# A change to a kernel

A Trainium2 kernel in raw Bass. Each change is traced through the code before it is run; then its result is given, and at the end why.

## The inputs

From the reference program:

~~~python
kernel_name = 'mk_flamingo_gated_d2_seqx_r4_b92ee8'
~~~

The reference program's inputs, by name, type and shape:

~~~text
x: float32 [16, 112, 1024]
ctx_4096: float32 [16, 375, 1024]
g_xattn: float32 [2]
g_ffn: float32 [2]
L0_xattn_Wq: float32 [1536, 1024]
L0_xattn_Wk: float32 [384, 1024]
L0_xattn_Wv: float32 [384, 1024]
L0_xattn_Wo: float32 [1024, 1536]
L0_ffn_weight_scales: float32 [1024, 64]
L0_ffn_weight_q: int32 [1024, 1024]
L1_xattn_Wq: float32 [1024, 1024]
L1_xattn_bq: float32 [1024]
L1_xattn_Wk: float32 [1024, 1024]
L1_xattn_bk: float32 [1024]
L1_ffn_W: float32 [1024, 1024]
L1_ffn_b: float32 [1024]
L1_ffn_A: float32 [64, 1024]
L1_ffn_B: float32 [1024, 64]
L1_ffn_gate_w: float32 [4, 1024]
L1_ffn_gate_b: float32 [4]
~~~

## The kernel

This version passes the check below. Parts that the changes do not touch are left out, as marked.

~~~python
from contextlib import ExitStack
import concourse.bass as bass
from concourse import mybir
F32 = mybir.dt.float32
F16 = mybir.dt.float16
BF16 = mybir.dt.bfloat16
I32 = mybir.dt.int32
ALU = mybir.AluOpType
ACT = mybir.ActivationFunctionType
AX = mybir.AxisListType
P = 128
B, Q, D = 16, 112, 1024
S = 375
R = B * Q
TILES = R // P
KD = D // P
H, KV, HD = 16, 4, 96
G = H // KV
QW, KW = H * HD, KV * HD
WA = QW + 2 * KW
KO = QW // P
KO_EARLY = 7
# ... lines 23 to 30 stand in the diff
CH = [(0, 128), (128, 128), (256, 119)]
HALF = 512
RING = 4
EPS = 1e-5
WS = 64.0
MS = 16.0
PASSES = ((0, 0), (0, 1), (1, 0))
def wait(eng, sem, value):
    if isinstance(value, int) and value <= 0:
        return
    eng.wait_ge(sem, value)
# ... lines 42 to 49 left out
def inside(t, n):
    return not isinstance(t, int) or 0 <= t < n
def rows(t, size):
    return bass.ds(t * size, size)
def layernorm(sb, sem, name, neg_half):
# ... lines 55 to 74 left out
    def scaled(dve, out, x, n, t):
        dve.wait_ge(rstd_ready, t + 1)
        return dve.tensor_scalar(out, x, mean_var[0:n, 0:1], rstd[0:n, 0:1], ALU.subtract, ALU.mult)
    return measure, root, scaled
def build(nc, x, ctx_nat, ctx_t, gates, wa, wo, q4, sc4, wq1, wk1, bq1, bk1, w1, b1, wag, wb, gate_b, out):
    qk_s = nc.dram_tensor("qk_scratch", [2, HD, H + KV, R], F16).ap()
    v_s = nc.dram_tensor("v_scratch", [R, 2, KW], F16).ap()
    o_s = nc.dram_tensor("o_scratch", [2, QW, R], F16).ap()
# ... lines 83 to 85 left out
    with ExitStack() as whole:
        def alloc(scope):
            def sb(name, shape, dt):
                return scope.enter_context(nc.sbuf_tensor(name, shape, dt))
            def pb(name, shape, dt):
                return scope.enter_context(nc.psum_tensor(name, shape, dt))
            return sb, pb
# ... lines 93 to 101 left out
        sb, _ = alloc(whole)
        ident32 = sb("ident32", [P, P], F32)
        ident = sb("ident", [P, P], F16)
# ... lines 105 to 109 left out
        with ExitStack() as mid:
            sb, _ = alloc(mid)
# ... lines 112 to 115 left out
            mm = nc.tensor.matmul
            with ExitStack() as ab:
                sb, _ = alloc(ab)
                wkv_p = sb("wkv_p", [P, 2, KD, 2 * KW], F16)
                with ExitStack() as aw:
                    sb, _ = alloc(aw)
# ... lines 122 to 131 left out
                    with ExitStack() as st:
                        sb, pb = alloc(st)
# ... lines 134 to 167 left out
                        def in_raw(n):
                            cols, parts = pieces[n][3:]
                            at = raw[:, n % RING, 0:cols]
# ... lines 171 to 178 left out
                        def _(sp):
                            for n, (src, _, _, cols, _) in enumerate(pieces):
                                wait(sp, w_lo, n - RING + 1)
                                sp.dma_start(raw[:, n % RING, 0:cols], src).then_inc(loaded[n % RING], 16)
# ... lines 183 to 186 left out
                        def _(pool):
# ... lines 188 to 194 left out
                            pool.tensor_copy(ident[:, :], ident32[:, :]).then_inc(ident_cast, 1)
# ... lines 196 to 199 left out
                        def _(act):
                            act.dma_start(gate_in[:, :], gates.to_broadcast([P, 4])).then_inc(small_loaded, 16)
# ... lines 202 to 205 left out
                            def high(n):
                                act.wait_ge(loaded[n % RING], 16 * (n // RING + 1))
                                act.activation(pieces[n][1], in_raw(n), ACT.Copy, scale=WS).then_inc(w_hi, 1)
# ... lines 209 to 224 left out
                            act.activation(s0[:, :], m_ps[:, 4, 0:1], ACT.Copy).then_inc(b_read, 1)
                        @block.vector
                        def _(dve):
                            def low(n):
                                _, hi_part, dst = pieces[n][0:3]
                                dve.wait_ge(loaded[n % RING], 16 * (n // RING + 1))
                                dve.wait_ge(w_hi, n + 1)
                                dve.scalar_tensor_tensor(out=dst, in0=in_raw(n), scalar=WS, in1=hi_part,
                                                         op0=ALU.mult, op1=ALU.subtract).then_inc(w_lo, 1)
# ... lines 234 to 244 left out
                            for i in range(2):
                                for part, src in ((0, bqk_hi32), (1, bqk_lo32)):
                                    for k in range(KD):
                                        dve.tensor_scalar(bias_bc[:, i, part, k, :], ones[:, :], src[:, i, k:k + 1], None,
                                                          ALU.mult).then_inc(bias_ready, 1)
                            dve.wait_ge(tanh_ready, 1)
                            dve.tensor_scalar(tg_wo[:, :], tg[:, 0:1], 1.0 / WS, None, ALU.mult).then_inc(tanh_scaled, 1)
                            dve.tensor_scalar(tg_w1[:, :], tg[:, 3:4], 1.0 / WS, None, ALU.mult).then_inc(tanh_scaled, 1)
                            for i in range(2 * KD):
                                m, h = divmod(i, 2)
                                dve.wait_ge(m_hi, i + 1)
                                dve.scalar_tensor_tensor(out=Mt[:, 1, m, h * HALF:(h + 1) * HALF],
                                                         in0=m_ps[:, i % BANKS, :], scalar=MS / (WS * WS),
                                                         in1=Mt[:, 0, m, h * HALF:(h + 1) * HALF],
                                                         op0=ALU.mult, op1=ALU.subtract).then_inc(m_lo, 1)
# ... lines 260 to 266 left out
                        def _(pe):
# ... lines 268 to 314 left out
                    def split_high(act, p, n, k):
                        if k == 0:
                            act.wait_ge(raw_loaded, 16 * (n + 1))
                        act.activation(cT[:, p, 0, k, 0:S], ctx_raw[:, k, :], ACT.Copy).then_inc(split_hi, 1)
# ... lines 319 to 324 left out
                    with ExitStack() as st:
                        sb, pb = alloc(st)
# ... lines 327 to 355 left out
                        def _(sp):
# ... lines 357 to 363 left out
                            def slot(j, p, t):
# ... lines 365 to 368 left out
                                if inside(t + 2, TILES):
                                    sp.wait_ge(ytr_done, t + 1)
                                    sp.dma_start(xin[:, p, :], x[rows(t + 2, P), :]).then_inc(x_loaded[p], 16)
                                sp.wait_ge(lo, NC * (t + 1))
                                sp.dma_start(v_s[rows(t, P), :, :], val[:, p, :, :]).then_inc(v_stored[p], 16)
                            run_slots(sp, slot, TILES)
                        @block.gpsimd
                        def _(pool):
# ... lines 377 to 384 left out
                        def _(act):
                            def yT_high(p, t):
                                act.wait_ge(ytr_done, t + 1)
                                act.activation(yT[:, p, 0, :, :], tr.rearrange("p h (k r) -> p (h k) r", r=P),
                                               ACT.Copy).then_inc(yT_hi, 1)
                            yT_high(0, 0)
                            def chunk(j, p, t, c):
                                act.wait_ge(proj, NC * t + c + 1)
                                if c < HC:
                                    wait(act, htr, HC * t + c - 1)
                                    dst = nat[:, (p + c) % 2, 0, :]
                                else:
                                    wait(act, v_stored[p], 16 * j)
                                    dst = val[:, p, 0, :]
                                scale = (1.0 if c >= QW // KW else HD ** -0.5) / WS
                                act.activation(dst, pr[:, c % 3, 0:KW], ACT.Copy, scale=scale).then_inc(hi, 1)
                            def head_read(j, p, t, c):
                                if (p + c) % 2 == 0:
# ... lines 403 to 405 left out
                                    act.activation(heads[:, p, :, G * c:G * (c + 1), :],
                                                   ht[0:HD, 0, :].rearrange("d (l g r) -> d l g r", l=2, g=G),
                                                   ACT.Copy).then_inc(ht_read[0], 1)
                            def store_heads(j, p, t):
# ... lines 410 to 412 left out
                                for part in range(2):
                                    act.dma_start(qk_s[part, :, :, rows(t, P)], heads[:, p, part, :, :]).then_inc(qk_stored[p], 16)
                            def store_w4(j, p, t):
                                for n, k, h in pieces_of(j, p, t):
                                    act.wait_ge(codes_free, n + 1)
                                    act.dma_start(w4_s[:, rows(n, HALF)], w4_out[:, h, :]).then_inc(w4_stored[h], 16)
# ... lines 419 to 435 left out
                        def _(dve):
# ... lines 437 to 445 left out
                            def chunk(j, p, t, c):
# ... lines 447 to 449 left out
                                dve.scalar_tensor_tensor(out=both[:, 1, :], in0=pr[:, c % 3, 0:KW], scalar=scale,
                                                         in1=both[:, 0, :], op0=ALU.mult, op1=ALU.subtract).then_inc(lo, 1)
# ... lines 452 to 462 left out
                            def dequantize(n, k, h, part):
# ... lines 464 to 479 left out
                                if part == 5:
                                    wait(dve, w4_stored[h], 16 * k)
                                    dve.tensor_tensor(w4_out[:, h, :], mag[:, :], scale4[:, :], ALU.mult).then_inc(codes_free, 1)
# ... lines 483 to 499 left out
                        def _(pe):
# ... lines 501 to 506 left out
                            def project(j, p, t, c):
                                wait(pe, lo, NC * t + c - 2)
                                for n, (a, b) in enumerate(PASSES):
                                    for k in range(KD):
                                        last = mm(pr[:, c % 3, 0:KW], yT[:, p, a, k, :], weight(b, k, c),
                                                  start=(n == 0 and k == 0), stop=(n == 2 and k == KD - 1))
                                last.then_inc(proj, 1)
                            def head_transposes(j, p, t, c):
# ... lines 515 to 518 left out
                                for part in range(2):
                                    for g in range(G):
                                        at = slice((part * G + g) * P, (part * G + g + 1) * P)
                                        if c < QW // KW:
                                            last = pe.transpose(ht[0:HD, bank, at], nat[:, bank, part, g * HD:(g + 1) * HD], ident[:, :])
                                        elif g < G - 1:
                                            last = pe.transpose(ht[0:HD, bank, at], nat[:, bank, part, g * P:g * P + HD], ident[:, :])
                                        else:
                                            for i in range(G - 1):
                                                last = pe.transpose(ht[32 * i:32 * i + 32, bank, at],
                                                                    nat[:, bank, part, i * P + HD:(i + 1) * P], ident[:, :])
# ... lines 530 to 538 left out
                                    if c == 3 and inside(t + 1, TILES):
                                        y_transposes(1 - p, t + 1)
                            run_slots(pe, slot, TILES)
                    retire_semaphores()
                wo_early = mid.enter_context(nc.sbuf_tensor("wo_early", [P, 2, KO_EARLY, D], F16, side="right"))
                with ExitStack() as st:
# ... lines 545 to 565 stand in the diff
                    kv_done, kv_hi, kv_lo = sem("b_kv_done"), sem("b_kv_hi"), sem("b_kv_lo")
                    top_scored, topped = sem("b_top_scored"), sem("b_topped")
                    turned, turn_free = sem("b_turned"), sem("b_turn_free")
                    row_loaded = [sem(f"b_row_loaded{i}") for i in range(2)]
                    scored, exped, p_lo = sem("b_scored"), sem("b_exped"), sem("b_p_lo")
                    pv, summed, o_read = sem("b_pv"), sem("b_summed"), sem("b_o_read")
                    o_hi, o_lo = sem("b_o_hi"), sem("b_o_lo")
                    o_stored = [sem(f"b_o_stored{i}") for i in range(2)]
                    wo_loaded, wo_hi, wo_lo = sem("b_wo_loaded"), sem("b_wo_hi"), sem("b_wo_lo")
                    def wo_chunk(b, i, odd):
                        if not isinstance(b, int) or b < B - 2:
                            return None
                        n, r = divmod(STEPS * (b - (B - 2)) + i, 2)
                        return n if r == odd and n < KO_EARLY else None
                    KEYS = [(Q + a, n) for a, n in CH] + [(0, Q)]
# ... lines 581 to 599 stand in the diff
                        def load_qk(j, p, b):
                            wait(sp, exped, 2 * STEPS * (b - 1))
                            for part in range(2):
                                sp.dma_start(qT[0:HD, p, part, :, :], qk_s[part, :, 0:H, rows(b, Q)]).then_inc(qk_loaded[p], 16)
# ... lines 604 to 610 stand in the diff
                        def load_row(p, b, half):
                            sp.wait_ge(turn_free, rows_turn(b, half) + 1)
# ... lines 613 to 622 stand in the diff
                            sp.wait_ge(qk_stored[i], 32 * (TILES // 2))
                            sp.wait_ge(w4_stored[i], 16 * KD)
                        for n in range(2):
# ... lines 626 to 651 stand in the diff
                    def _(pool):
                        def split_piece(p, b, k):
                            if k == 0:
                                wait(pool, kv_done, 6 * (b - 1))
                            split_low(pool, p, b, k)
                        def prob_low(b, i):
                            n = STEPS * b + i
# ... lines 659 to 665 stand in the diff
                            pool.tensor_tensor(oo[:, g % 2, 1, :], o32[:, g % 2, :], oo[:, g % 2, 0, :],
                                               ALU.subtract).then_inc(o_lo, 1)
# ... lines 668 to 678 stand in the diff
                                    prob_low(b + 1, 0)
# ... lines 680 to 687 stand in the diff
                            if k == 0:
                                wait(act, kv_done, 6 * (b - 1))
                            split_high(act, p, b, k)
                        def block_high(p, b, k):
                            act.wait_ge(kv_done, 6 * b + k + 1)
                            if k < 3:
                                act.activation(kT[0:HD, p, 0, k, Q:SA], kv_ps[0:HD, k % 2, 0:S], ACT.Copy,
                                               scale=1.0 / WS).then_inc(kv_hi, 1)
                                act.activation(kT[32 * k:32 * k + 32, p, 0, 3, Q:SA], kv_ps[HD:P, k % 2, 0:S], ACT.Copy,
                                               scale=1.0 / WS).then_inc(kv_hi, 1)
                            else:
                                n = CH[k - 3][1]
                                act.activation(vv[0:n, p, k - 3, 0, :, 0:HD],
# ... lines 701 to 709 stand in the diff
                            m = KEYS[c][1]
# ... lines 711 to 727 stand in the diff
                            act.dma_start(wo_in[:, :], wo[:, n, :]).then_inc(wo_loaded, 16)
                        def wo_high(n):
                            act.wait_ge(wo_loaded, 16 * (n + 1))
# ... lines 731 to 739 stand in the diff
                                if i < STEPS - 1:
# ... lines 741 to 751 stand in the diff
                                    wo_load(wo_chunk(b, i, 0))
# ... lines 753 to 760 stand in the diff
                            dve.wait_ge(kv_hi, kv_count(b, k))
                            if k < 3:
                                dve.scalar_tensor_tensor(out=kT[0:HD, p, 1, k, Q:SA], in0=kv_ps[0:HD, k % 2, 0:S], scalar=1.0 / WS,
                                                         in1=kT[0:HD, p, 0, k, Q:SA], op0=ALU.mult, op1=ALU.subtract).then_inc(kv_lo, 1)
                                part = slice(32 * k, 32 * k + 32)
                                dve.scalar_tensor_tensor(out=kT[part, p, 1, 3, Q:SA], in0=kv_ps[HD:P, k % 2, 0:S], scalar=1.0 / WS,
                                                         in1=kT[part, p, 0, 3, Q:SA], op0=ALU.mult, op1=ALU.subtract).then_inc(kv_lo, 1)
                            else:
                                n = CH[k - 3][1]
                                dve.scalar_tensor_tensor(out=vv[0:n, p, k - 3, 1, :, 0:HD],
                                                         in0=kv_ps[0:n, k % 2, 0:KW].rearrange("s (g d) -> s g d", g=KV),
                                                         scalar=1.0 / WS, in1=vv[0:n, p, k - 3, 0, :, 0:HD],
                                                         op0=ALU.mult, op1=ALU.subtract).then_inc(kv_lo, 1)
                        def top(b, t):
                            dve.wait_ge(top_scored, H // 2 * b + t + 1)
                            dve.tensor_reduce(nmax[:, 2 * t:2 * t + 2], mx_ps[0:Q, :, 0:SA], AX.X, ALU.max,
# ... lines 777 to 800 stand in the diff
                        for t in range(4):
                            top(0, t)
                        block_low(0, 0, 4)
                        for t in range(4, 8):
                            top(0, t)
                        block_low(0, 0, 5)
                        def slot(j, p, b):
# ... lines 808 to 831 stand in the diff
                            k, r = divmod(m, BLOCK)
                            i, d = divmod(r, KD)
                            u, w = PASSES[i]
                            if m == 0:
                                pe.wait_ge(split_lo, KD * (b + 1))
                            if r == 0:
                                wait(pe, kv_lo, kv_count(b, k - 2) if k >= 2 else kv_count(b - 1, k + 4))
                            if k < 3:
                                last = mm(kv_ps[:, k % 2, 0:S], wkv_p[:, w, d, k * P:(k + 1) * P], cT[:, p, u, d, 0:S],
                                          start=(r == 0), stop=(r == BLOCK - 1))
                            else:
                                a, n = CH[k - 3]
                                last = mm(kv_ps[0:n, k % 2, 0:KW], cT[:, p, u, d, a:a + n], wkv_p[:, w, d, KW:2 * KW],
# ... lines 845 to 847 left out
                        def top_scores(j, p, b, t):
                            if t == 0:
                                pe.wait_ge(kv_hi, kv_count(b, 2))
                                pe.wait_ge(qk_loaded[p], 64 * (j + 1))
                            wait(pe, topped, H // 2 * b + t)
                            for i in range(2):
                                h = 2 * t + i
                                last = mm(mx_ps[0:Q, i, 0:SA], qT[0:HD, p, 0, h, :], kT[0:HD, p, 0, h // G, 0:SA],
                                          start=True, stop=True)
                            last.then_inc(top_scored, 1)
# ... lines 858 to 864 stand in the diff
                            g, c = divmod(i, 4)
                            a, m = KEYS[c]
                            if i == 0:
                                pe.wait_ge(kv_lo, kv_count(b, 2))
                                pe.wait_ge(ones_ready, 2)
                                pe.wait_ge(row_loaded[0], 16 * (b + 1))
                            if i == STEPS // 2:
                                pe.wait_ge(row_loaded[1], 16 * (b + 1))
                            wait(pe, exped, 2 * (n - 1))
                            for x, (u, w) in enumerate(PASSES):
                                e = HD + 1 if x == 0 else HD
# ... lines 876 to 940 stand in the diff
                xin = sb("c_x", [P, 2, D], F32)
                oT = sb("c_oT", [P, 2, 2, KO, P], F16)
                x1 = xin
                wo_late = sb("c_wo_late", [P, 2, KO - KO_EARLY, D], F16)
                w4 = sb("c_w4", [P, KD * D], BF16)
# ... lines 946 to 956 left out
                x_ps = pb("c_x_ps", [P, 2, HALF], F32)
                f_ps = pb("c_f_ps", [P, 2, HALF], F32)
                t_ps = pb("c_t_ps", [P, 2, HALF], F32)
                tr = pb("c_tr", [P, 2, 1024], F16)
# ... lines 961 to 982 left out
                def _(sp):
                    def load(j, p, t):
                        wait(sp, x1_ready, 2 * (t - 1))
                        for part in range(2):
                            sp.dma_start(oT[:, p, part, :, :], o_s[part, :, rows(t, P)].rearrange(
                                "(k p) r -> p k r", p=P)).then_inc(o_loaded[p], 16)
                        wait(sp, x2_ready, 2 * (t - 1))
                        sp.dma_start(xin[:, p, :], x[rows(t, P), :]).then_inc(x_loaded[p], 16)
# ... lines 991 to 996 left out
                    def slot(j, p, s):
                        if isinstance(s, int) and s == SLOTS - 2:
                            load_raw(sp, B, 0)
                        if inside(s, TILES) and inside(s + 1, TILES) and not (isinstance(s, int) and s == 0):
                            load(j + p, 1 - p, s + 1)
                        if inside(s - 1, TILES):
                            sp.wait_ge(x2_ready, 2 * s)
                            sp.wait_ge(qb_ready, s)
                            sp.dma_start(x2_s[rows(s - 1, P), 0:D + 1], x2[:, 1 - p, 0:D + 1]
# ... lines 1006 to 1011 left out
                def _(pool):
# ... lines 1013 to 1022 left out
                def _(act):
                    for k in range(KO - KO_EARLY):
                        act.wait_ge(w_loaded[k % 3], 16 * (k // 3 + 1))
                        act.activation(wo_late[:, 0, k, :], stage[k % 3][:, :], ACT.Copy, scale=WS).then_inc(w_hi, 1)
                    def slot(j, p, s):
                        if inside(s - 1, TILES):
                            act.wait_ge(y1tr, s)
                            act.activation(y1T[:, :], tr[:, 0, :].bitcast(BF16), ACT.Copy).then_inc(y1T_ready, 1)
                        if inside(s - 1, TILES):
                            for h in range(2):
                                act.wait_ge(f_done, 2 * (s - 1) + h + 1)
                                wait(act, x2_ready, 2 * (s - 2) + h + 1)
                                act.activation(f_b[:, h, :], f_ps[:, h, :], ACT.Copy).then_inc(f_read, 1)
                        if inside(s - 2, TILES):
                            act.wait_ge(ttr, s - 1)
                            wait(act, t_stored, 32 * (s - 2))
                            act.activation(tT[:, 0, :], tr32, ACT.Copy).then_inc(tT_hi, 1)
# ... lines 1040 to 1045 left out
                        if inside(s - 1, TILES):
                            act.wait_ge(y2tr, s)
                            act.activation(y2T[:, 0, :], tr32, ACT.Copy).then_inc(y2T_hi, 1)
# ... lines 1049 to 1053 left out
                def _(dve):
                    for k in range(KO - KO_EARLY):
                        dve.wait_ge(w_hi, k + 1)
                        dve.scalar_tensor_tensor(out=wo_late[:, 1, k, :], in0=stage[k % 3][:, :], scalar=WS,
                                                 in1=wo_late[:, 0, k, :], op0=ALU.mult, op1=ALU.subtract).then_inc(w_lo, 1)
                    def residual1(j, p, t, h):
# ... lines 1060 to 1063 left out
                        dve.scalar_tensor_tensor(out=x1[:, p, cols], in0=x_ps[:, h, :], scalar=tg_wo[:, :],
                                                 in1=xin[:, p, cols], op0=ALU.mult, op1=ALU.add).then_inc(x1_ready, 1)
                    def slot(j, p, s):
# ... lines 1067 to 1086 left out
                        if inside(s - 1, TILES):
                            dve.wait_ge(y2_ready, s)
                            dve.tensor_tensor_reduce(out=junk[:, :], in0=y2[:, :], in1=u_bc[:, :], scale=1.0, scalar=0.0,
                                                     op0=ALU.mult, op1=ALU.add, accum_out=qb[:, :]).then_inc(dotted, 1)
# ... lines 1091 to 1113 left out
                def _(pe):
                    def out_proj(j, p, t, h, first=0, end=KO):
# ... lines 1116 to 1119 left out
                        for k in range(first, end):
                            w, at = (wo_early, k) if k < KO_EARLY else (wo_late, k - KO_EARLY)
                            if isinstance(t, int) and t == 0 and k >= KO_EARLY:
                                pe.wait_ge(w_lo, at + 1)
# ... lines 1124 to 1128 left out
                    def turned(src, done):
# ... lines 1130 to 1177 left out
        with ExitStack() as st:
            sb, pb = alloc(st)
# ... lines 1180 to 1191 left out
            ex = sb("d_exp", [Q, S + 1], F32)
            pn = sb("d_prob", [Q, S + 1], F32)
            pp = sb("d_prob_p", [Q, 2, S + 1], F16)
            pT = sb("d_probT", [P, 2, 3, Q], F16)
# ... lines 1196 to 1206 left out
            s_ps = pb("d_s_ps", [P, HALF], F32)
# ... lines 1208 to 1218 left out
            scored, maxed, biased, exped = sem("d_scored"), sem("d_maxed"), sem("d_biased"), sem("d_exped")
            shifted = sem("d_shifted")
            inverted, normed, p_hi, p_lo = sem("d_inverted"), sem("d_normed"), sem("d_p_hi"), sem("d_p_lo")
# ... lines 1222 to 1235 left out
            def _(sp):
# ... lines 1237 to 1241 left out
                def load_rows(p, b):
                    wait(sp, x3_ready, 2 * (b - 1))
                    for part in range(2):
                        sp.dma_start(tT[:, p, part, :, :], t_s[part, :, :, rows(b, Q)]).then_inc(tx_loaded[p], 16)
                    sp.dma_start(x2[:, p, 0:D + 1], x2_s[rows(b, Q), 0:D + 1]).then_inc(tx_loaded[p], 16)
# ... lines 1247 to 1255 left out
                sp.dma_start(tg_b[:, :], b1.to_broadcast([P, D])).then_inc(small_loaded, 16)
                sp.dma_start(gate_bias[:, :], gate_b.to_broadcast([P, NG])).then_inc(small_loaded, 16)
# ... lines 1258 to 1261 left out
                def slot(j, p, s):
# ... lines 1263 to 1267 left out
                    if inside(s - 1, B):
                        sp.wait_ge(res_ready, 2 * s)
                        sp.dma_start(out[rows(s - 1, Q), :], res[:, 1 - p, :]).then_inc(stored[1 - p], 16)
# ... lines 1271 to 1274 left out
            def _(pool):
# ... lines 1276 to 1280 left out
                def slot(j, p, s):
                    if isinstance(s, int) and s == 0:
                        natural_low(0)
                    if inside(s, B):
                        pool.wait_ge(p_hi, s + 1)
                        wait(pool, ptr, s)
                        pool.tensor_tensor(pp[:, 1, 0:S], pn[:, 0:S], pp[:, 0, 0:S], ALU.subtract).then_inc(p_lo, 1)
# ... lines 1288 to 1296 left out
            def _(act):
                def natural_high(b):
                    act.wait_ge(cn_loaded, 48 * (b + 1))
                    wait(act, attended, 2 * b)
                    for c, (a, n) in enumerate(CH):
                        act.activation(cn[0:n, 0, c, :], cn_raw[0:n, c, :], ACT.Copy).then_inc(cn_hi, 1)
                def small_high():
                    act.wait_ge(small_loaded, 64)
                    act.activation(wag_p[:, 0, :, :], ag_in[:, :, :], ACT.Copy, scale=WS).then_inc(small_split, 1)
                    act.activation(wb_p[:, 0, :], b_in[:, :], ACT.Copy, scale=WS).then_inc(small_split, 1)
                def weight_high(k):
                    act.wait_ge(w_loaded[k % RING], 16 * (k // RING + 1))
                    act.activation(w1_p[:, 0, k, :], stage[:, k % RING, :], ACT.Copy, scale=WS).then_inc(w_hi, 1)
                def slot(j, p, s):
                    if inside(s - 1, B):
                        act.wait_ge(y3tr, s)
                        act.activation(y3T[:, 0, :, :].rearrange("p (h k) r -> p h k r", h=2), y3_ps,
                                       ACT.Copy).then_inc(y3T_hi, 1)
# ... lines 1315 to 1320 left out
                    if inside(s, B):
                        act.wait_ge(biased, s + 1)
                        wait(act, normed, s)
                        act.activation(ex[:, 0:S], s_ps[0:Q, 0:S], ACT.Exp, bias=sm[:, 2:3], scale=SCALE,
                                       accum_out=sm[:, 3:4]).then_inc(exped, 1)
# ... lines 1326 to 1328 left out
                    if inside(s - 1, B):
                        act.wait_ge(gate, GATE_STEPS * (s - 1) + 3)
                        act.activation(gp[:, :], gs[:, :], ACT.Exp, accum_out=sm[:, 12:13]).then_inc(gate_exp, 1)
                    if inside(s, B):
                        act.wait_ge(ptr, s + 1)
                        for c, (a, n) in enumerate(CH):
                            for part in range(2):
                                o = (part * 3 + c) * Q
                                act.activation(pT[0:n, part, c, :], tr[0:n, 0, o:o + Q], ACT.Copy).then_inc(pT_ready, 1)
# ... lines 1338 to 1352 left out
            def _(dve):
# ... lines 1354 to 1468 left out
            def _(pe):
# ... lines 1470 to 1584 left out
~~~

## The check

Each version is built for the chip and then run in the instruction-level simulator with its race detector on. The run must end, and the outputs must be finite and agree with the reference within bounds. A version can fail by a data race, a semaphore race, a deadlock, NaN or inf, wrong values, a read of memory that it has not written, or a refusal by the build. The simulator fills memory that was never written with NaN and refuses most reads of bytes that still belong to an earlier tile.

## Change 1, to the kernel above

~~~diff
--- before.py
+++ after.py
@@ -23,8 +23,6 @@
 SA = S + Q
 STEPS = 16
 SPLIT_AT = 7
-VW = HD + 2
-OC = G * HD // P
 LR = 64
 NG = 4
 RANKS = (8, 16, 32, 64)
@@ -545,21 +543,20 @@
                     sb, pb = alloc(st)
                     wo_in = sb("b_wo_in", [P, D], F32)
                     kT = sb("b_kT", [HD + 1, 2, 2, KV, SA + 1], F16)
-                    vv = sb("b_v", [P, 2, 4, 2, KV, VW], F16)
+                    vv = sb("b_v", [P, 2, 4, 2, KV, P], F16)
                     qT = sb("b_qT", [HD + 1, 2, 2, H, Q], F16)
                     nmax = sb("b_nmax", [Q, H], F16)
                     nrow = sb("b_nrow", [H // 2, 2, Q], F16)
                     ex = sb("b_exp", [P, 2, G * Q], F32)
-                    pT = sb("b_probT", [P, 2, 4, 2, G * Q], F16)
-                    rs = sb("b_rsum", [Q, 2, G], F32)
-                    o32 = sb("b_o32", [Q, 2, KW], F32)
-                    oo = sb("b_o", [Q, 2, 2, KW], F16)
-                    oT = sb("b_oT", [P, 2, 2 * OC * Q], F16)
+                    pT = sb("b_probT", [P, 4, 2, G * Q], F16)
+                    rs = sb("b_rsum", [HD, G * Q], F32)
+                    o32 = sb("b_o32", [HD, 2, G * Q], F32)
+                    oo = sb("b_o", [HD, 2, 2, G * Q], F16)
                     kv_ps = pb("b_kv_ps", [P, 2, HALF], F32)
                     mx_ps = pb("b_mx_ps", [P, 2, HALF], F32)
                     s_ps = pb("b_s_ps", [P, 2, HALF], F32)
-                    o_ps = pb("b_o_ps", [P, HALF], F32)
-                    tr_ps = pb("b_tr_ps", [P, 1024], F16)
+                    o_ps = pb("b_o_ps", [P, 2, HALF], F32)
+                    tr_ps = s_ps[0:H // 2, 0, G * Q:G * Q + Q // 2].bitcast(F16)
                     ones_ready = sem("b_ones_ready")
                     qk_loaded = [sem(f"b_qk_loaded{i}") for i in range(2)]
                     v_loaded = [sem(f"b_v_loaded{i}") for i in range(2)]
@@ -581,19 +578,13 @@
                     BLOCK = 3 * KD
                     READ_AT = (2, 4, 6, 9, 12, 15)
                     TOP_AT = 7
+                    TURN_AT = 11
                     def projected_in(i):
                         return range(12 * i, 12 * i + 12) if i < 6 else range(8 * i + 24, 8 * i + 32) if i < 15 else ()
                     def kv_count(b, k):
                         return 9 * b + (2 * k + 2 if k < 3 else k + 4)
-                    def out_turn(b, g):
-                        last = isinstance(b, int) and b == B - 1
-                        if g >= 2:
-                            return 6 * (b + 1) + g - (4 if last else 2)
-                        return 6 * b + 2 + 2 * g - (1 if g and last else 0)
                     def rows_turn(b, half):
-                        if isinstance(b, int) and b == 0:
-                            return half
-                        return 6 * (b - 1) + 3 + 2 * half
+                        return 2 * b + half
                     block = st.enter_context(nc.Block())
                     @block.sync
                     def _(sp):
@@ -604,7 +595,7 @@
                                 sp.dma_start(kT[0:HD, p, part, :, 0:Q],
                                              qk_s[part, :, H:H + KV, rows(b, Q)]).then_inc(qk_loaded[p], 16)
                         def load_v(j, p, b):
-                            wait(sp, pv, KV * (b - 1))
+                            wait(sp, pv, STEPS * (b - 1))
                             for part in range(2):
                                 sp.dma_start(vv[0:Q, p, 3, part, :, 0:HD],
                                              v_s[rows(b, Q), part, :].rearrange("r (g d) -> r g d", g=KV)).then_inc(v_loaded[p], 16)
@@ -613,10 +604,10 @@
                             sp.dma_start(qT[HD:HD + 1, p, 0, half * H // 2:(half + 1) * H // 2, :],
                                          nrow[:, half, :]).then_inc(row_loaded[half], 16)
                         def store(b, g):
-                            sp.wait_ge(turn_free, out_turn(b, g) + 1)
+                            sp.wait_ge(o_lo, KV * b + g + 1)
                             for part in range(2):
-                                dst = o_s[part, g * G * HD:(g + 1) * G * HD, rows(b, Q)].rearrange("(c k) r -> k c r", k=P)
-                                src = oT[:, g % 2, part * OC * Q:(part + 1) * OC * Q].rearrange("k (c r) -> k c r", c=OC)
+                                dst = o_s[part, g * G * HD:(g + 1) * G * HD, rows(b, Q)].rearrange("(h d) r -> d h r", d=HD)
+                                src = oo[:, g % 2, part, :].rearrange("d (h r) -> d h r", h=G)
                                 sp.dma_start(dst, src).then_inc(o_stored[g % 2], 16)
                         for i in range(2):
                             sp.wait_ge(v_stored[i], 16 * (TILES // 2))
@@ -626,26 +617,24 @@
                             load_qk(0, n, n)
                             load_v(0, n, n)
                         load_row(0, 0, 0)
-                        load_row(0, 0, 1)
                         def slot(j, p, b):
+                            load_row(p, b, 1)
                             if inside(b - 1, B):
-                                load_row(p, b, 1)
                                 if inside(b + 1, B):
                                     load_qk(j, 1 - p, b + 1)
                             if inside(b + 2, B):
                                 load_raw(sp, b + 2, b + 2)
                             if inside(b - 1, B):
-                                store(b - 1, 2)
                                 if inside(b + 1, B):
                                     load_v(j, 1 - p, b + 1)
                                 store(b - 1, 3)
                             store(b, 0)
+                            store(b, 1)
                             if inside(b + 1, B):
                                 load_row(1 - p, b + 1, 0)
-                            store(b, 1)
+                            store(b, 2)
                         run_slots(sp, slot, B)
-                        for g in (2, 3):
-                            store(B - 1, g)
+                        store(B - 1, 3)
                         for i in range(2):
                             sp.wait_ge(o_stored[i], 32 * B * KV // 2)
                     @block.gpsimd
@@ -659,7 +648,7 @@
                             g, c = divmod(i, 4)
                             m = KEYS[c][1]
                             pool.wait_ge(exped, 2 * n + 2)
-                            pool.tensor_tensor(pT[0:m, g % 2, c, 1, :], ex[0:m, i % 2, :], pT[0:m, g % 2, c, 0, :],
+                            pool.tensor_tensor(pT[0:m, c, 1, :], ex[0:m, i % 2, :], pT[0:m, c, 0, :],
                                                ALU.subtract).then_inc(p_lo, 1)
                         def out_low(b, g):
                             pool.wait_ge(o_hi, KV * b + g + 1)
@@ -668,11 +657,11 @@
                         prob_low(0, 0)
                         def slot(j, p, b):
                             for i in range(STEPS):
-                                if i % 4 == 0:
-                                    if i >= 8:
-                                        out_low(b, i // 4 - 2)
+                                if i % 4 == 3:
+                                    if i >= 7:
+                                        out_low(b, i // 4 - 1)
                                     elif inside(b - 1, B):
-                                        out_low(b - 1, i // 4 + 2)
+                                        out_low(b - 1, 3)
                                 if i < STEPS - 1:
                                     prob_low(b, i + 1)
                                 elif inside(b + 1, B):
@@ -680,8 +669,7 @@
                                 if SPLIT_AT <= i < SPLIT_AT + KD and inside(b + 2, B):
                                     split_piece(p, b + 2, i - SPLIT_AT)
                         run_slots(pool, slot, B)
-                        for g in (2, 3):
-                            out_low(B - 1, g)
+                        out_low(B - 1, 3)
                     @block.scalar
                     def _(act):
                         def split_piece(p, b, k):
@@ -701,9 +689,12 @@
                                                kv_ps[0:n, k % 2, 0:KW].rearrange("s (g d) -> s g d", g=KV), ACT.Copy,
                                                scale=1.0 / WS).then_inc(kv_hi, 1)
                         def row_read(b, half):
-                            act.wait_ge(turned, rows_turn(b, half) + 1)
+                            if isinstance(b, int) and b == 0 and half == 0:
+                                act.wait_ge(turned, 1)
+                            else:
+                                act.wait_ge(scored, STEPS * b + (3 if half else TURN_AT + 2 - STEPS))
                             wait(act, row_loaded[half], 16 * b)
-                            act.activation(nrow[:, half, :], tr_ps[0:H // 2, 0:Q], ACT.Copy).then_inc(turn_free, 1)
+                            act.activation(nrow[:, half, :], tr_ps, ACT.Copy).then_inc(turn_free, 1)
                         def exponent(b, i):
                             n = STEPS * b + i
                             g, c = divmod(i, 4)
@@ -711,17 +702,16 @@
                             act.wait_ge(scored, n + 1)
                             wait(act, p_lo, n - 1)
                             act.activation(ex[0:m, i % 2, :], s_ps[0:m, i % 2, 0:G * Q], ACT.Exp).then_inc(exped, 1)
-                            if c == 0:
-                                wait(act, pv, KV * b + g - 1)
-                            act.activation(pT[0:m, g % 2, c, 0, :], s_ps[0:m, i % 2, 0:G * Q], ACT.Exp).then_inc(exped, 1)
+                            wait(act, pv, n - 3)
+                            act.activation(pT[0:m, c, 0, :], s_ps[0:m, i % 2, 0:G * Q], ACT.Exp).then_inc(exped, 1)
                         def out_high(b, g):
                             act.wait_ge(o_read, KV * b + g + 1)
+                            wait(act, o_stored[g % 2], 32 * (2 * b + g // 2))
                             act.activation(oo[:, g % 2, 0, :], o32[:, g % 2, :], ACT.Copy).then_inc(o_hi, 1)
                         for k in range(5):
                             block_high(0, 0, k)
                         row_read(0, 0)
                         block_high(0, 0, 5)
-                        row_read(0, 1)
                         exponent(0, 0)
                         def wo_load(n):
                             wait(act, wo_lo, n)
@@ -731,9 +721,9 @@
                             act.activation(wo_early[:, 0, n, :], wo_in[:, :], ACT.Copy, scale=WS).then_inc(wo_hi, 1)
                         def slot(j, p, b):
                             for i in range(STEPS):
-                                if i == 0 and inside(b - 1, B):
+                                if i == 1:
                                     row_read(b, 1)
-                                if i == 12 and inside(b + 1, B):
+                                if i == TURN_AT and inside(b + 1, B):
                                     row_read(b + 1, 0)
                                 if i in READ_AT and inside(b + 1, B):
                                     block_high(1 - p, b + 1, READ_AT.index(i))
@@ -741,11 +731,11 @@
                                     exponent(b, i + 1)
                                 elif inside(b + 1, B):
                                     exponent(b + 1, 0)
-                                if i % 4 == 0:
-                                    if i >= 8:
-                                        out_high(b, i // 4 - 2)
+                                if i % 4 == 2:
+                                    if i >= 6:
+                                        out_high(b, i // 4 - 1)
                                     elif inside(b - 1, B):
-                                        out_high(b - 1, i // 4 + 2)
+                                        out_high(b - 1, 3)
                                 if SPLIT_AT <= i < SPLIT_AT + KD and inside(b + 2, B):
                                     split_piece(p, b + 2, i - SPLIT_AT)
                                 if wo_chunk(b, i, 0) is not None:
@@ -753,8 +743,7 @@
                                 if wo_chunk(b, i, 1) is not None:
                                     wo_high(wo_chunk(b, i, 1))
                         run_slots(act, slot, B)
-                        for g in (2, 3):
-                            out_high(B - 1, g)
+                        out_high(B - 1, 3)
                     @block.vector
                     def _(dve):
                         def block_low(p, b, k):
@@ -777,24 +766,18 @@
                                               negate=True).then_inc(topped, 1)
                         def out_scaled(b, g):
                             n = KV * b + g
-                            dve.wait_ge(pv, n + 1)
-                            sums = o_ps[0:Q, 0:G * VW].rearrange("q (h d) -> q h d", h=G)
-                            dve.reciprocal(rs[:, g % 2, :].rearrange("q h -> q h ()"), sums[:, :, HD:HD + 1]).then_inc(summed, 1)
-                            dve.wait_ge(summed, n + 1)
+                            dve.wait_ge(pv, STEPS * b + 4 * g + 4)
+                            for k in range(G - 1):
+                                dve.reciprocal(rs[32 * k:32 * k + 32, :], o_ps[HD:P, g % 2, 0:G * Q]).then_inc(summed, 1)
+                            dve.wait_ge(summed, 3 * n + 3)
                             wait(dve, o_lo, n - 1)
-                            dve.tensor_tensor(o32[:, g % 2, :].rearrange("q (h d) -> q h d", h=G), sums[:, :, 0:HD],
-                                              rs[:, g % 2, :].rearrange("q h -> q h ()").to_broadcast([Q, G, HD]),
-                                              ALU.mult).then_inc(o_read, 1)
-                        def out_turned(j, p, b, g):
-                            dve.wait_ge(turned, out_turn(b, g) + 1)
-                            wait(dve, o_stored[g % 2], 32 * (2 * b + g // 2))
-                            dve.tensor_copy(oT[:, g % 2, :], tr_ps[:, 0:2 * OC * Q]).then_inc(turn_free, 1)
+                            dve.tensor_tensor(o32[:, g % 2, :], o_ps[0:HD, g % 2, 0:G * Q], rs[:, :], ALU.mult).then_inc(o_read, 1)
                         def wo_low(n):
                             dve.wait_ge(wo_loaded, 16 * (n + 1))
                             dve.wait_ge(wo_hi, n + 1)
                             dve.scalar_tensor_tensor(out=wo_early[:, 1, n, :], in0=wo_in[:, :], scalar=WS,
                                                      in1=wo_early[:, 0, n, :], op0=ALU.mult, op1=ALU.subtract).then_inc(wo_lo, 1)
-                        dve.memset(vv[:, :, :, 0, :, HD:HD + 1], 1.0).then_inc(ones_ready, 1)
+                        dve.memset(vv[:, :, :, 0, :, HD:P], 1.0).then_inc(ones_ready, 1)
                         dve.memset(kT[HD:HD + 1, :, 0, :, :], 1.0).then_inc(ones_ready, 1)
                         for k in range(4):
                             block_low(0, 0, k)
@@ -808,24 +791,17 @@
                             for i in range(STEPS):
                                 if i in READ_AT and inside(b + 1, B):
                                     block_low(1 - p, b + 1, READ_AT.index(i))
-                                if i % 4 == 3:
-                                    if i >= 7:
+                                if i % 4 == 1:
+                                    if i >= 5:
                                         out_scaled(b, i // 4 - 1)
                                     elif inside(b - 1, B):
                                         out_scaled(b - 1, 3)
-                                if i % 4 == 2:
-                                    if i >= 10:
-                                        out_turned(j, p, b, i // 4 - 2)
-                                    elif inside(b - 1, B):
-                                        out_turned(j, p, b - 1, i // 4 + 2)
                                 if TOP_AT <= i < TOP_AT + 8 and inside(b + 1, B):
                                     top(b + 1, i - TOP_AT)
                                 if wo_chunk(b, i, 1) is not None:
                                     wo_low(wo_chunk(b, i, 1))
                         run_slots(dve, slot, B)
                         out_scaled(B - 1, 3)
-                        for g in (2, 3):
-                            out_turned(0, 0, B - 1, g)
                     @block.tensor
                     def _(pe):
                         def project(p, b, m):
@@ -858,7 +834,9 @@
                         def row_turned(b, half):
                             pe.wait_ge(topped, H // 2 * b + 4 * half + 4)
                             wait(pe, turn_free, rows_turn(b, half))
-                            pe.transpose(tr_ps[0:H // 2, 0:Q], nmax[:, half * H // 2:(half + 1) * H // 2],
+                            if not (isinstance(b, int) and b == 0 and half == 0):
+                                pe.wait_ge(exped, 2 * (STEPS * b + (1 if half else TURN_AT - STEPS)))
+                            pe.transpose(tr_ps, nmax[:, half * H // 2:(half + 1) * H // 2],
                                          ident[0:Q, 0:Q]).then_inc(turned, 1)
                         def scores(j, p, b, i):
                             n = STEPS * b + i
@@ -876,65 +854,49 @@
                                 last = mm(s_ps[0:m, i % 2, 0:G * Q], kT[0:e, p, w, g, a:a + m],
                                           qT[0:e, p, u, g * G:(g + 1) * G, :], start=(x == 0), stop=(x == 2))
                             last.then_inc(scored, 1)
-                        def attend(j, p, b, g, h):
-                            if h == 0:
-                                if g == 0:
-                                    pe.wait_ge(kv_lo, kv_count(b, 5))
-                                    pe.wait_ge(v_loaded[p], 32 * (j + 1))
-                                pe.wait_ge(p_lo, STEPS * b + 4 * g + 4)
-                                wait(pe, o_read, KV * b + g)
-                            for c, (_, n) in enumerate(KEYS):
-                                for u, w in PASSES:
-                                    e = HD if w else HD + 1
-                                    last = mm(o_ps[0:Q, h * VW:h * VW + e], pT[0:n, g % 2, c, u, h * Q:(h + 1) * Q],
-                                              vv[0:n, p, c, w, g, 0:e], start=(c == 0 and u == 0 and w == 0),
-                                              stop=(c == 3 and u == 1))
-                            if h == G - 1:
-                                last.then_inc(pv, 1)
-                        def out_turned(b, g):
-                            pe.wait_ge(o_lo, KV * b + g + 1)
-                            wait(pe, turn_free, out_turn(b, g))
-                            for part in range(2):
-                                for c in range(OC):
-                                    at = (part * OC + c) * Q
-                                    last = pe.transpose(tr_ps[:, at:at + Q], oo[:, g % 2, part, c * P:(c + 1) * P], ident[0:Q, 0:Q])
-                            last.then_inc(turned, 1)
+                        def attend(j, p, b, i):
+                            g, c = divmod(i, 4)
+                            n = KEYS[c][1]
+                            if i == 0:
+                                pe.wait_ge(kv_lo, kv_count(b, 5))
+                                pe.wait_ge(v_loaded[p], 32 * (j + 1))
+                            if c == 0:
+                                wait(pe, o_read, KV * b + g - 1)
+                            pe.wait_ge(p_lo, STEPS * b + i + 1)
+                            for x, (u, w) in enumerate(PASSES):
+                                e = HD if w else P
+                                last = mm(o_ps[0:e, g % 2, 0:G * Q], vv[0:n, p, c, w, g, 0:e], pT[0:n, c, u, :],
+                                          start=(c == 0 and x == 0), stop=(c == 3 and x == 2))
+                            last.then_inc(pv, 1)
                         for m in range(4 * BLOCK):
                             project(0, 0, m)
                         for t in range(8):
                             top_scores(0, 0, 0, t)
                             for m in range(4 * BLOCK + 6 * t, 4 * BLOCK + 6 * t + 6):
                                 project(0, 0, m)
-                            if t % 4 == 3:
-                                row_turned(0, t // 4)
+                        row_turned(0, 0)
                         scores(0, 0, 0, 0)
                         def slot(j, p, b):
                             for i in range(STEPS):
-                                if i >= 4:
-                                    attend(j, p, b, i // 4 - 1, i % 4)
+                                if i >= 1:
+                                    attend(j, p, b, i - 1)
                                 elif inside(b - 1, B):
-                                    attend(j - 1 + p, 1 - p, b - 1, 3, i)
+                                    attend(j - 1 + p, 1 - p, b - 1, STEPS - 1)
+                                if i == 1:
+                                    row_turned(b, 1)
+                                if i == TURN_AT and inside(b + 1, B):
+                                    row_turned(b + 1, 0)
                                 if i < STEPS - 1:
                                     scores(j, p, b, i + 1)
                                 elif inside(b + 1, B):
                                     scores(j + p, 1 - p, b + 1, 0)
-                                if i % 4 == 2:
-                                    if i >= 10:
-                                        out_turned(b, i // 4 - 2)
-                                    elif inside(b - 1, B):
-                                        out_turned(b - 1, i // 4 + 2)
                                 if inside(b + 1, B):
                                     if TOP_AT <= i < TOP_AT + 8:
                                         top_scores(j + p, 1 - p, b + 1, i - TOP_AT)
-                                    if i in (11, 15):
-                                        row_turned(b + 1, i // 4 - 2)
                                     for m in projected_in(i):
                                         project(1 - p, b + 1, m)
                         run_slots(pe, slot, B)
-                        for h in range(G):
-                            attend(B // 2 - 1, 1, B - 1, 3, h)
-                        for g in (2, 3):
-                            out_turned(B - 1, g)
+                        attend(B // 2 - 1, 1, B - 1, STEPS - 1)
                 del used[:]
             with ExitStack() as st:
                 sb, pb = alloc(st)
~~~

### Trace

1. The hunks in order.
 - Constants: `VW` and `OC` go.
 - Buffers: `vv` widens to `P` columns and `pT` loses its double buffer. `rs`, `o32` and `oo` become head-dimension major, and `oT` goes. `o_ps` has two banks, and `tr_ps` becomes `s_ps[0:8, 0, 448:504]` viewed as F16.
 - Counts: `TURN_AT = 11` arrives, `out_turn` goes, and `rows_turn` becomes `2 * b + half`.
 - SP: `load_v` waits on a per-step `pv`. `store` waits on `o_lo` and reads `oo`. Rows and stores are reordered.
 - Pool: `pT` indices change, and `out_low` runs at i%4==3.
 - ACT: `row_read` waits on `scored`, `exponent` on `pv` n-3, and `out_high` on `o_stored`.
 - DVE: three reciprocals and one multiply per group; the output turn goes; the ones memset is wider.
 - PE: `row_turned` gains an `exped` wait, `attend` runs per chunk with V stationary, and the output transposes go.

2. Space. PSUM holds kv 2 + mx 2 + s 2 + o 2 = 8 banks, as before. SBUF per partition: `vv` +3840, `pT` -7168, `rs` +1760, `o32` +512, `oo` +512, `oT` -2688, so the net is -3232 bytes. `tr_ps` ends at float column 504 of 512, and 56 words hold 112 halves. It starts on a word and the count is even, so the transpose writes whole aligned words.

3. Do the scores destroy the turned row? For half 1, PE slot i=1 runs `row_turned(b, 1)` and then `scores(b, 2)`, both in bank 0. The scores write columns 0:448 with `start=True`. The Trainium skill's PSUM page says that a first matmul clears bits over the bank, not data, so columns 448:504 survive. The old `attend` relied on that too: four head groups started in one bank and were read together.

4. Do ACT and PE meet in bank 0? `row_turned(b, 1)` waits for `exped` >= 2(16b+1), so both reads of `exponent(b, 0)` are done. `row_read(b, 1)` waits for `scored` >= 16b+3, the end of `scores(b, 2)`. The next bank-0 write is `scores(b, 4)`, which waits for `exped` >= 2(16b+3). ACT reaches that count in `exponent(b, 2)`, after `row_read` in its strict FIFO.
 - Half 0: the turn waits for 2(16b+11), so step 10 is read. `row_read(b+1, 0)` waits for `scored` >= 16b+13, the end of `scores(b, 12)`. `scores(b, 14)` waits for 2(16b+13), which follows the read.
 - Prologue: `scores(0, 0)` waits for `row_loaded[0]` >= 16, which follows `row_read(0, 0)` and its DMA. The bank is kept apart everywhere.

5. Is the prologue a cycle? ACT waits in `row_read(0, 0)` before `block_high(0, 0, 5)`. PE reaches `row_turned(0, 0)` after all 144 projections and eight top scores. Block 5 begins with a wait for the low part of block 3 only. Tops 4 to 7 need `block_low` 4, whose high part ACT issued before `row_read`. Nothing PE does earlier needs `block_high` 5, so the chain ends.

6. Row buffers. `nmax` columns 0:16 are rewritten by `top(b+1, t)` after `top_scored`, and PE issues those matmuls from slot 7, after the half-1 transpose at slot 1. TensorE matmuls complete in order. `row_turned(b+1, 0)` at slot 11 needs `topped` 8(b+1)+4, and top scores 0..3 ran at PE slots 7..10. `nrow` is rewritten after `row_loaded[half]` >= 16b. `turn_free` counts 2b+half, and each block adds exactly two. SP's half-1 load needs ACT slot 1, and `scores(b, 8)` consumes it at PE slot 7.

7. Single-buffered `pT`. Step n rewrites chunk c, last read by `attend` n-4, which raises `pv` to n-3. ACT waits for exactly n-3 before writing part 0. Pool writes part 1 after `exped` 2n+2, hence later. Pool's earlier read of part 0 is covered by `p_lo` n-1. `attend` waits for `p_lo` 16b+i+1. At n=4 the wait is 1, and at n=255 it is 252. No write overtakes a read.

8. Attention arithmetic. `vv[0:n, p, c, w, g, 0:e]` is stationary, giving output rows d and columns (head, query). Pass (0,0) has e=128 and starts the group; (0,1) has e=96; (1,0) has e=128. Rows 96..127 thus sum high and low probabilities against ones. The memset covers columns 96..127 of part 0 in both slots and all four chunks, and `scores` i=0 waits for `ones_ready` 2 before any attend. The moving width of 448 fits a bank.

9. `o_ps` banks. Group g waits for `o_read` >= 4b+g-1, meaning group g-2 was read. DVE waits for `pv` 16b+4g+4, the fourth step of the group. PE then fills the other bank.

10. Reciprocals. Rows 96..127 go to 0..31, 32..63 and 64..95 of `rs`, 32 partitions each, the shift that `block_low` uses for `kT[part]`. The multiply has one PSUM input and waits for `summed` 3n+3. Question: is `rs`, now single, overwritten under the previous multiply? Both are DVE instructions. The Trainium skill says the next op starts only when the pipe is empty, and limits its warning to read after write. The write comes after the old read, with another instruction between (`block_low` or `top`) in most slots. How the detector treats such a pair is not printed; in-order execution closes it on the engine.

11. `oo` and stores. `out_high` waits for `o_stored[g%2]` >= 32(2b+g//2), exactly the earlier stores of that parity, so part 0 is free; Pool follows `o_hi`. `o32` is rewritten after `o_lo` n-1, so group n-2 was read by ACT and Pool. The destination `(h d) r -> d h r` matches source columns h*112+r. The final wait of 1024 per parity equals 32 stores of 32.

12. Slot order for group g: attend ends at PE 4g+4, DVE runs at 4g+5, ACT at 4g+6, Pool at 4g+7. Group 3 wraps to slots 0, 1, 2, 3. SP runs `load_row(b,1)`, `load_qk`, `load_v` (`pv` >= 16b, PE slot 0), `store(b-1,3)`, `store(b,0)`, `store(b,1)` (Pool 11), `load_row(b+1,0)` (ACT 11), `store(b,2)` (Pool 15). PE needs the row at slot 15, and `store(b,1)` needs only slot 11. ACT's `out_high(b,1)` at slot 10 needs `store(b-1,3)`, available after Pool 3. ACT's row read at 11 needs PE 11, which needs DVE 10, whose slot 9 needs ACT 9 and PE 8. Every edge points backwards. The body of `load_raw` is left out; its place is unchanged.

13. V reload. `load_v(b+1)` overwrites slot 1-p after `pv` 16b, the last attend of block b-1. `block_high` k>=3 follows `kv_done` from projections issued after that attend. The tail `attend(..., 15)` is followed by one output on each engine.

14. No fault was found. The riskiest new access is the turned row inside score bank 0; it is closed by `act.wait_ge(scored, ...)` with the `exped` waits of `row_turned` and `scores`. Some doubt remains over `rs` under the detector. The forecast is a pass.

Verdict before the run: it passes the check (chance of passing: 82 in 100).

### Result

The version failed with a data race.

~~~text
RaceCondition: Single-core race (core 0)
WRITE(b_rsum) without proper synchronization with prior op READ(b_rsum) which is DVE instruction #993, but this WRITE is only synchronized with DVE instructions through #992.
Prior Instruction I-5825 : DVE TensorTensor wait:S[b_o_lo]>=58 out=[dt.float32@b_o32_set+448:[[896, 96], [1, 448]]] in=[dt.float32@b_o_ps_set+512:[[1024, 96], [1, 448]], dt.float32@b_rsum_set:[[448, 96], [1, 448]]] op=AluOpType.mult  update:S[b_o_read]++1
Current Instruction I-5827 : DVE Reciprocal wait:S[b_pv]>=244 out=[dt.float32@b_rsum_set:[[448, 32], [1, 448]]] in=[dt.float32@b_o_ps_set+98304:[[1024, 32], [1, 448]]]  update:S[b_summed]++1
~~~

## Trying a fix

The message puts `wait:S[b_o_lo]>=58` on the prior TensorTensor: n - 1 = 58, so it is the multiply of group 59, which reads `rs`. The current Reciprocal waits `pv` >= 244 = 4 * 60 + 4, so it is the first one of group 60 and writes `rs` rows 0 to 31. The change dropped the index `g % 2` from `rs`, so consecutive groups share it. The `pv` wait does not cover the multiply of group 59: PE's own wait for group 60 is `o_read` >= 59, which leaves it out. In block 15 `block_low` and `top` no longer run between the two. Step 10 let engine order stand for completion. The repair needs `o_read` >= n before the reciprocals; that keeps `rs` single. `o32`, `oo` and `pT` already have such waits.

~~~diff
--- before.py
+++ after.py
@@ -768,4 +768,5 @@
                             n = KV * b + g
                             dve.wait_ge(pv, STEPS * b + 4 * g + 4)
+                            wait(dve, o_read, n)
                             for k in range(G - 1):
                                 dve.reciprocal(rs[32 * k:32 * k + 32, :], o_ps[HD:P, g % 2, 0:G * Q]).then_inc(summed, 1)
~~~

Groups 0 to n-1 raise `o_read` to exactly n, the last by the multiply that read `rs`. The wait therefore covers that read before all three reciprocals. It depends only on earlier DVE instructions, so it adds no cycle, and later increments follow it on DVE. No buffer or total changes. Groups 61 to 63, the tail and the later phases have not yet run, so a fault hidden there is the remaining risk; the printed waits show none. Chance of passing: 88 in 100.

The patched version passed the check.

The run confirms that the added wait removes the reported race and that no other fault shows through the tail; the patched version was not run on a chip. The patch cures the fault and keeps the single `rs`. Restoring `g % 2` on `rs` would be another repair; it was not run.

The first try says "`block_low` and `top` no longer run between the two". `top` runs in slots 7 to 14, never between slots 1 and 5.

## Why change 1 failed

The detector's rule, as the message shows it: a write after a read, both on DVE, needs a semaphore wait, direct or through other engines, or an explicit drain, that covers the read. The count in `pv` does not carry the last multiply's `o_read`, since ACT issues `exponent(b, 3)` before `out_high(b - 1, 3)` in slot 2.

Before the change `rs[:, g % 2, :]` alternated, and `pv` already implied `o_read` n, because the old `attend` waited for `KV * b + g`.

On a chip, likely only the checker objects. The Trainium skill's VectorE model holds an instruction whose PSUM input starts in another quadrant than the last PSUM read. Here that is partition 96 after partition 0, so the reciprocal starts after the multiply has finished. Not run on a chip.

The trace in hindsight. Step 10 reached the exact pair, then dismissed it: "How the detector treats such a pair is not printed; in-order execution closes it on the engine". It left out the VectorE page's qualifier that a next op that is not held starts earlier; the quadrant change at this pair was never tested.

Its other support, "with another instruction between (`block_low` or `top`) in most slots", names the wrong protection. For b<15 the pair is ordered by the `kv_hi` wait of the `block_low` in slot 4 (9, 12 and 15 for the later pairs), whose count ACT raises after `out_high` has seen `o_read`. The guard `inside(b + 1, B)` removes it at b=15.

Tracing `pv` 244 back through `p_lo` 244 to `exponent(15, 3)`, which ACT issues before its wait for `o_read` 60, would have shown the gap. Step 14 kept the doubt but forecast a pass. The space sum in step 2 and the counts in steps 7, 9 and 11 recount correctly.

To carry over. When a double-buffered scratch becomes single, find the semaphore wait that carries its last read to the next write on the same engine. Repeat the search in the last block, where guarded work that supplied the ordering disappears.
